# A change to a kernel

A Trainium2 kernel in Tile. Each change is traced through the code before it is run; then its result is given, and at the end why.

## The inputs

From the reference program:

~~~python
kernel_name = 'mk_gnn_resnorm_d1_gnn_r8_2c994b'
~~~

The reference program's inputs, by name, type and shape:

~~~text
x: float32 [6250, 64]
src: int32 [206250]
dst: int32 [206250]
edge_attr_64: float32 [206250, 64]
L0_gnn_u: float32 [1, 16]
L0_gnn_W1a: float32 [128, 128]
L0_gnn_b1a: float32 [128]
L0_gnn_W1b: float32 [64, 128]
L0_gnn_b1b: float32 [64]
L0_gnn_W2a: float32 [128, 128]
L0_gnn_b2a: float32 [128]
L0_gnn_W2b: float32 [64, 128]
L0_gnn_b2b: float32 [64]
L0_gnn_Wr: float32 [64, 128]
L0_gnn_br: float32 [64]
~~~

## The kernel

This version passes the check below. Parts that the changes do not touch are left out, as marked.

~~~python
from contextlib import ExitStack
import concourse.bass as bass
import concourse.tile as tile
from concourse import mybir
from concourse._compat import with_exitstack
from concourse.masks import make_identity
F32 = mybir.dt.float32
BF16 = mybir.dt.bfloat16
I32 = mybir.dt.int32
U16 = mybir.dt.uint16
AF = mybir.ActivationFunctionType
ALU = mybir.AluOpType
PSUM = bass.MemoryType.PSUM
DRAM = bass.MemoryType.DRAM
P = 128
EPS = 1e-5
GRP = 52
SUB = 4
RUNS = 4
RED = 8
# ... lines 21 to 39 left out
):
    nc = tc.nc
    N, D = x.shape
    H = w1aT.shape[1]
# ... lines 44 to 47 left out
    NS = -(-(NT + NB) // (RUNS * RED)) * RUNS * RED
    RUN = NS // RUNS
    NPAD = NS - NT
    W = D + 2
    const = ctx.enter_context(tc.tile_pool(name="const", bufs=1))
# ... lines 53 to 63 left out
    iota_i = const.tile([P, P], I32, name="iota_i")
    nc.gpsimd.iota(iota_i, pattern=[[1, P]], base=0, channel_multiplier=0)
# ... lines 66 to 69 left out
    before = const.tile([P, P], F32, name="before")
    nc.vector.tensor_scalar(before, diff_i, 0.0, None, op0=ALU.is_gt)
# ... lines 72 to 135 left out
    with tc.tile_pool(name="sort", bufs=1) as sp, tc.tile_pool(name="sort_ps", bufs=1, space=PSUM) as spp:
# ... lines 137 to 143 left out
        cnt = sp.tile([P, NB], F32, name="cnt")
# ... lines 145 to 149 left out
        ps = spp.tile([P, 2, NB], F32, name="cnt_ps")
# ... lines 151 to 172 left out
        nc.vector.scalar_tensor_tensor(pads, tiles, float(P), total, op0=ALU.mult, op1=ALU.subtract)
# ... lines 174 to 201 left out
    with (
        tc.tile_pool(name="slot", bufs=2) as slp,
        tc.tile_pool(name="slot1", bufs=1) as slp1,
        tc.tile_pool(name="orow", bufs=2) as op,
        tc.tile_pool(name="ew", bufs=3) as ew,
        tc.tile_pool(name="eps", bufs=2, space=PSUM) as eps_p,
# ... lines 208 to 292 left out
    with (
        tc.tile_pool(name="rd", bufs=3) as rp,
        tc.tile_pool(name="rd_ps", bufs=6, space=PSUM) as rpp,
    ):
        was = None
        for t0 in range(0, RUN, RED):
            rt = rp.tile([P, RUNS, RED, W], F32, name="rt")
            nc.sync.dma_start(rt, rows_v[:, :, t0 : t0 + RED, :])
            oh = rp.tile([P, RUNS, RED, P], F32, name="oh")
# ... lines 302 to 308 left out
            for j in range(RED):
                ps = rpp.tile([P, RUNS, D + 1], F32, name="sum_ps")
# ... lines 311 to 324 left out
    with (
        tc.tile_pool(name="node1", bufs=1) as n1,
        tc.tile_pool(name="nw", bufs=3) as nw,
        tc.tile_pool(name="nw_ps", bufs=2, space=PSUM) as nps,
# ... lines 329 to 350 left out
        for b0 in range(0, NB, SUB):
# ... lines 352 to 394 left out
NEAR = 8
# ... lines 396 to 402 left out
SUMS, TILES = 3, 12
# ... lines 404 to 411 left out
JOIN, QUAD, QROWS = 3, 4, 3
# ... lines 413 to 440 left out
):
    nc = tc.nc
    D, N = xT.shape
    H = w1aT.shape[1]
# ... lines 445 to 450 left out
    W = H + 2
    BLK = NG
    HALF = -(-NB // 2)
    T = BLK + 1
    TJ = T + 1
# ... lines 456 to 462 left out
    def joined(k):
        if not JOIN_FROM <= k < JOIN_TO:
            return 0
        return 2 if TWICE_FROM <= k < TWICE_TO else 1
    def direct(k):
        return BLK - JOIN * joined(k)
# ... lines 469 to 480 left out
    def quads_of(b, n):
        nodes = min(N, (b + 1) * P) - b * P
        mean = JOIN * P * nodes * (1 / N - 1 / E)
# ... lines 484 to 494 left out
    for e, n in enumerate(EPOCHS):
# ... lines 496 to 500 left out
        def top_of(b):
            nodes, mean, dev = edges_of(b, n, ep_.first)
            own = sum(own_of(b, nodes, k, JOIN * joined(k), BLK) for k in blks)
# ... lines 504 to 513 left out
        assert all(a <= b for a, b in zip(lo, ep_.low))
# ... lines 515 to 519 left out
    assert JOIN_TO == EPOCHS[0]
    def quads_top(b):
        nodes, mean, dev = quads_of(b, qep.end)
        own = sum(own_of(b, nodes, k, 0, JOIN * joined(k)) for k in range(qep.first, qep.end))
# ... lines 524 to 532 left out
    assert all(a <= b for a, b in zip(lo, qep.low))
# ... lines 534 to 536 left out
    assert min(st.at for ep_ in (*epochs, qep) for st in ep_.steps) + LATE >= TWICE_TO + LEAD
# ... lines 538 to 544 left out
    assert NE == BUFS
    const = ctx.enter_context(tc.tile_pool(name="fconst", bufs=1))
    dram = ctx.enter_context(tc.tile_pool(name="fdram", bufs=1, space=DRAM))
    buffers = [dram.tile([NB * STRIDE, W], F32, name=f"rows{i}") for i in range(BUFS)]
    for e, ep_ in enumerate(epochs):
        ep_.rows = buffers[e % BUFS]
    qep.rows = dram.tile([(NQ + NREST) * QUAD, W], F32, name="quads")
    relt = dram.tile([NGR, NG * P], BF16, name="relt")
    ytab = dram.tile([NB * P, H], F32, name="ytab")
    by_edge = ctx.enter_context(ExitStack())
    ep = by_edge.enter_context(tc.tile_pool(name="fedge", bufs=1))
    base_i = const.tile([1, NGR], I32, name="base_i")
    nc.sync.dma_start(base_i, first.rearrange("(o g) -> o g", o=1))
    rt_all = ep.tile([P, READS, RD * W], F32, name="rt")
    rts = [rt_all[:, i, :].rearrange("p (t f) -> p t f", f=W) for i in range(READS)]
    def lent(i, n):
        return rt_all.rearrange("p i f -> p (i f)")[:, i : i + n]
    src_i = lent(0, NT).bitcast(I32)
    nc.sync.dma_start(src_i[:, :HEAD], srcT[:, :HEAD])
    near_i = const.tile([P, NEAR], I32, name="near_i")
    nc.sync.dma_start(near_i[D:, :], first[:NEAR].rearrange("(o g) -> o g", o=1).to_broadcast([WIN, NEAR]))
# ... lines 566 to 573 left out
    w1x_t = const.tile([D + 1, H], F32, name="w1x_t")
# ... lines 575 to 577 left out
    mvs = const.tile([P, MV, H], F32, name="mv")
    nc.scalar.dma_start(mvs[:D], w1aT[D:, None, :].to_broadcast([D, MV, H]))
    mv = [mvs[:, i, :] for i in range(MV)]
    zT = const.tile([P, NB * P], F32, name="zT")
    near = lent(2 * NT + NG * P * 3 // 2, NEAR * WIN).rearrange("p (g w) -> p g w", w=WIN)
    nc.vector.memset(zT[:D, N:], 0.0)
    spare = lent(2 * NT + NG * P * 3 // 2 + NEAR * WIN, 3 * P).rearrange("p (i q) -> p i q", i=3)
    iota_i = spare[:, 0, :].bitcast(I32)
    nc.gpsimd.iota(iota_i, pattern=[[1, P]], base=0, channel_multiplier=0)
    diff_i = spare[:, 1, :].bitcast(I32)
    nc.gpsimd.iota(diff_i, pattern=[[1, P]], base=0, channel_multiplier=-1)
    eye_b = spare[:, 2, :]
    nc.vector.tensor_scalar(eye_b, diff_i, 0.0, BIG, op0=ALU.is_equal, op1=ALU.mult)
    ones = const.tile([P, P], F32, name="ones")
    nc.vector.memset(ones, 1.0)
    part_i = const.tile([P, 1], I32, name="part_i")
# ... lines 594 to 597 left out
    for e, ep_ in enumerate(epochs):
        ep_.tot = const.tile([P, 2 * HALF], F32, name=f"tot{e}")
    win_i = const.tile([1, NGR], I32, name="win_i")
# ... lines 601 to 603 left out
    rowidx = ep.tile([P, RING * NG], I32, name="rowidx")
    def bins(c0, c1):
        tmp_i = lent(NT, NT)[:, c0:c1].bitcast(I32)
# ... lines 607 to 611 left out
    make_identity(nc, ident)
    padrow = const.tile([P, PADT * W], F32, name="padrow")
    nc.gpsimd.memset(padrow, 0.0)
    eps = const.tile([P, 1], F32, name="eps")
    nc.gpsimd.memset(eps, EPS)
    shared = const.tile([P, QROWS * QUAD * W + JOIN * QUAD * P], F32, name="shared")
    part = const.tile([P, NB, H + 1], F32, name="part")
    with (
# ... lines 620 to 627 stand in the diff
        slp = by_slot.enter_context(tc.tile_pool(name="slot", bufs=2))
        slp1 = by_slot.enter_context(tc.tile_pool(name="slot1", bufs=1))
        slm = by_slot.enter_context(tc.tile_pool(name="joinp", bufs=4))
        orows = [op.tile([P, BLK, W + 1], F32, name=f"orow{i}") for i in range(ROWS)]
        mrows = [
            shared[:, i * QUAD * W : (i + 1) * QUAD * W].rearrange("p (r f) -> p r f", f=W) for i in range(QROWS)
        ]
        join_oh = shared[:, QROWS * QUAD * W :][:, : JOIN * QUAD * P].rearrange("p (t q) -> p t q", t=JOIN)
        for r in orows:
            nc.gpsimd.memset(r[:, :, H], 1.0)
# ... lines 638 to 640 left out
        dst_i = lent(2 * NT, NG * P)[:NGR].bitcast(I32)
# ... lines 642 to 644 left out
        at_i = const.tile([NGR, 1], I32, name="at_i")
# ... lines 646 to 661 left out
        def y_rows(b_lo, b_hi):
            for b0 in range(b_lo, b_hi, SUB):
                n = min(SUB, b_hi - b0)
                ps = hp.tile([P, SUB, H], F32, name="h_ps")
                for j in range(n):
                    b = b0 + j
                    nc.tensor.matmul(
                        ps[:, j, :], zT[: D + 1, b * P : (b + 1) * P], w1x_t, start=True, stop=True
                    )
                nc.scalar.copy(part[:, b0 : b0 + n, :H], ps[:, :n, :])
# ... lines 672 to 690 stand in the diff
                d = BLK - JOIN * joints
                nc.vector.memset(words, 1.0 + 0x3F80 * 2.0**-23)
                v = words.rearrange("p (b t) -> p b t", t=TJ)
                for c in (0, d + 1, TJ, TJ + d + 1):
                    if c % 2 == 0:
                        nc.vector.memset(v[:, :, c // 2], 1.0)
# ... lines 697 to 703 stand in the diff
        one_w = const.tile([P, P], BF16, name="one_w")
        nc.vector.memset(one_w, 1.0)
        before_w = const.tile([P, P], BF16, name="before_w")
        nc.vector.scalar_tensor_tensor(
            before_w, diff_i, 0.0, eye_b, op0=ALU.is_gt, op1=ALU.add
# ... lines 709 to 717 stand in the diff
            near_f[D:, :], near_i[D:, :], float(N - WIN), in_win[D:, :], op0=ALU.min, op1=ALU.add
        )
        none_b = const.tile([P, 2 * HALF], BF16, name="none_b")
        nc.vector.memset(none_b, 0.0)
        NBAD = 14 + 5 * NE + 2 * len(FULL) + 2 * len(FULLQ)
        bad = const.tile([P, NBAD], F32, name="bad")
        nc.vector.memset(bad, 0.0)
        early = const.tile([P, 2 * HALF], F32, name="early")
        quad_ramp = const.tile([P, QUAD, P], F32, name="quad_ramp")
        cumq = const.tile([P, 2 * HALF], F32, name="cumq")
        bases = const.tile([P, 2, 2 * HALF + 1], F32, name="bases")
        most_q = const.tile([P, 1], F32, name="most_q")
        qplace = const.tile([P, 2], F32, name="qplace")
        qidx = const.tile([P, NJOIN], I32, name="qidx")
        def join_consts():
            for g in range(QUAD):
                nc.vector.tensor_scalar(
                    quad_ramp[:, g, :], ramp, float(QUAD), BIG + g, op0=ALU.mult, op1=ALU.add
                )
            nc.vector.tensor_scalar(
                cumq, ramp[:, : 2 * HALF], float(QUAD * QSTRIDE), float(-QUAD * NQ), op0=ALU.mult, op1=ALU.add
            )
            nc.vector.memset(bases, 0.0)
            nc.vector.memset(most_q, 0.0)
            for i in range(2):
                nc.vector.tensor_scalar(qplace[:, i : i + 1], part_f, float(NQ + i * P), None, op0=ALU.add)
        def quads_now(t):
            nc.vector.scalar_tensor_tensor(
                t, ramp[:, : 2 * HALF], float(-QUAD * QSTRIDE), cumq, op0=ALU.mult, op1=ALU.add
            )
            nc.vector.tensor_scalar(t, t, float(QUAD * NQ), None, op0=ALU.add)
        def wrong(tot, tiles, sign, pool):
            for b0, b1 in ((0, NB - 1), (NB - 1, NB)):
                if tiles[b0] > 0:
                    over = pool.tile([P, NB], F32, name="over")
                    nc.vector.tensor_scalar(
                        over[:, b0:b1], tot[:, b0:b1], float(tiles[b0] * P), None, op0=sign, op1=ALU.add,
                        accum_out=bad[:, state["bad"] :][:, :1],
                    )
                    state["bad"] += 1
        def tiles_of(lo, hi_):
# ... lines 759 to 764 left out
        def bins_of(k):
            ep_ = epoch_of[k]
            c0 = k * BLK
            oh = ohs.pop(k)
            if joined(k) != joined(k - 1):
                starts_at(joined(k))
            t = TJ if joined(k) else T
            had = slp.tile([P, 2 * HALF * t], BF16, name="had", padded_shape=[P, 2 * HALF * TJ])
            by_bin = oh.rearrange("p (b t) -> p b t", t=t)
            d = direct(k)
            for t0, c, n in ((1, c0 + BLK - d, d), (d + 2, c0, BLK - d)):
                if n == 0:
                    continue
                nc.vector.tensor_tensor(
                    by_bin[:, :, t0 : t0 + n],
                    ramp[:, : 2 * HALF, None].to_broadcast([P, 2 * HALF, n]),
# ... lines 781 to 791 stand in the diff
        ohs = {}
        def carried(k):
            t, d = (TJ if joined(k) else T), direct(k)
            oh = ohs[k] = slp.tile([P, 2 * HALF * t], BF16, name="bins", padded_shape=[P, 2 * HALF * TJ])
            by_bin = oh.rearrange("p (b t) -> p b t", t=t)
            if k == epoch_of[k].first:
                nc.vector.memset(by_bin[:, :, 0], 0.0)
            elif k < JOIN_FROM:
                nc.vector.tensor_tensor(
                    by_bin[:, :, 0], hads[k - 1][:, :, BLK], ramp[:, 1:2].to_broadcast([P, 2 * HALF]), op=ALU.mult
                )
            elif joined(k) and joined(k - 1) == joined(k):
                nc.scalar.copy(by_bin[:, :, 0 : d + 2 : d + 1], hads[k - 1][:, :, d : d + 2])
                return
            else:
                nc.scalar.copy(by_bin[:, :, 0], hads[k - 1][:, :, direct(k - 1)])
            if joined(k):
                nc.scalar.copy(by_bin[:, :, d + 1], none_b)
        def counts_of(k, oh, had):
            t = oh.shape[2]
            ps = cnt
            for i in range(2):
                v = ps[:, i, : HALF * t].rearrange("p (b t) -> p b t", t=t)
                b = slice(i * HALF, (i + 1) * HALF)
                nc.tensor.matmul(v, one_w, had[:, b, :], start=True, stop=False)
                nc.tensor.matmul(v[:, :, : t - 1], before_w, oh[:, b, 1:], start=False, stop=True)
                if joined(k) == 2:
                    nc.tensor.matmul(of_first[:, i, :], one_w, had[:, b, direct(k) + 1 + JOIN], start=True, stop=True)
            return ps
        def slots(k, ps):
            ep_ = epoch_of[k]
            c0 = k * BLK
            at = (k - ep_.first) % SEG * BLK
            if at == 0:
                m = min(ep_.end - k, SEG) * BLK
                state["bin"] = slp1.tile([P, SEG * BLK], F32, name="bin_at")[:, :m]
                nc.vector.tensor_scalar(
                    state["bin"], hi[:, c0 : c0 + m], float(STRIDE), -BIG, op0=ALU.mult, op1=ALU.add
                )
            t, j0 = (TJ if joined(k) else T), JOIN * joined(k)
            n = BLK - j0
            v = ps[:, :, : HALF * t].rearrange("p i (b t) -> p i b t", t=t)
            row = slp.tile([P, T], F32, name="row")[:, :n]
# ... lines 835 to 839 left out
            nc.vector.scalar_tensor_tensor(
                rowidx[:, k % RING * BLK + j0 : (k % RING + 1) * BLK], row, BIG + STRIDE - 1,
                state["bin"][:, at + j0 : at + BLK], op0=ALU.min, op1=ALU.add,
            )
            if joined(k):
# ... lines 845 to 848 left out
            for st in ep_.steps[:-1]:
                if k + 1 == st.at:
                    full = slp1.tile([P, 2 * HALF], F32, name="full")
                    by_now(full)
                    wrong(full, st.hi, ALU.is_lt, slp)
            if k + 1 == ep_.end:
                by_now(ep_.tot)
                if (ep_.end - ep_.first) * BLK > 255:
                    most = slp.tile([P, 2 * HALF], F32, name="most")
                    nc.vector.tensor_scalar(
                        most, hads[k][:, :, n], 255.5, None, op0=ALU.is_gt, op1=ALU.add,
# ... lines 860 to 862 left out
        offs, qtot = {}, const.tile([P, 2 * HALF], F32, name="qtot")
        def quads(k, v):
            d, g = direct(k), joined(k)
            of_all = v[:, :, :, TJ - 1]
            n_i = slp1.tile([P, 2, 2, HALF], I32, name="n_i")
            nc.vector.tensor_scalar(n_i[:, 0], of_all if g == 1 else of_first, float(QUAD - 1), None, op0=ALU.add)
            if g == 2:
                nc.vector.scalar_tensor_tensor(
                    n_i[:, 1], of_all, float(2 * (QUAD - 1)), n_i[:, 0], op0=ALU.add, op1=ALU.subtract
# ... lines 872 to 874 left out
            for i in range(g):
                nc.vector.tensor_tensor_scan(
                    bases[:, i, 1:], ones[:, : 2 * HALF], n_i[:, i], 0.0, op0=ALU.mult, op1=ALU.add
                )
            for i in range(g):
                off = offs[k, i] = slm.tile([P, 2 * HALF], F32, name="off_q")
                nc.vector.scalar_tensor_tensor(
                    off, bases[:, i, : 2 * HALF], float(QUAD * P * (join_at[k] + i)), cumq, op0=ALU.add, op1=ALU.subtract
                )
                nc.vector.tensor_tensor(cumq, n_i[:, i], cumq, op=ALU.add)
                nc.vector.tensor_max(most_q, most_q, bases[:, i, 2 * HALF :])
            if g == 2:
                second = slp1.tile([P, 2, HALF], F32, name="second")
                nc.vector.tensor_tensor(
                    second, bases[:, 1, : 2 * HALF].rearrange("p (i b) -> p i b", i=2), of_first, op=ALU.subtract
                )
            at = slp1.tile([P, 2, HALF, 2 * JOIN], F32, name="at_q")
            for i in range(g):
                of = slice(i * JOIN, (i + 1) * JOIN)
                base = second if i else bases[:, 0, : 2 * HALF].rearrange("p (i b) -> p i b", i=2)
                nc.vector.tensor_tensor(
                    at[:, :, :, of], v[:, :, :, d + 1 : d + 1 + g * JOIN][:, :, :, of],
                    base[:, :, :, None].to_broadcast([P, 2, HALF, JOIN]), op=ALU.add,
                )
            nc.vector.tensor_reduce(
                z_ps[:, : g * JOIN], at[:, :, :, : g * JOIN].rearrange("p i b t -> p t i b"),
                axis=mybir.AxisListType.XY, op=ALU.max,
            )
            if k + 1 == EARLY:
                now = slp1.tile([P, 2 * HALF], F32, name="full")
                quads_now(now)
                wrong(now, qep.low, ALU.is_gt, slp)
            for st in qep.steps[:-1]:
                if k + 1 == st.at:
                    now = slp1.tile([P, 2 * HALF], F32, name="full")
                    quads_now(now)
                    wrong(now, st.hi, ALU.is_lt, slp)
            if k + 1 == qep.end:
                quads_now(qtot)
                over = slp.tile([P, 1], F32, name="over_q")
                nc.vector.tensor_scalar(
                    over, most_q, float(QUAD * P), None, op0=ALU.is_gt, op1=ALU.add,
                    accum_out=bad[:, state["bad"] :][:, :1],
                )
                state["bad"] += 1
        joins = {}
        def join_marks(k, i):
            m = joins[k, i] = (
                ohp.tile([P, TILES, P], F32, name="oh").rearrange("p t n -> p (t n)").rearrange("p (t q) -> p t q", t=JOIN)
                if i else join_oh
            )
            nc.vector.tensor_tensor(
                m, quad_ramp.rearrange("p g q -> p (g q)")[:, None, :].to_broadcast([P, JOIN, QUAD * P]),
                z_ps[:, i * JOIN : (i + 1) * JOIN, None].to_broadcast([P, JOIN, QUAD * P]), op=ALU.is_equal,
            )
        def mrow_of(k, i):
            m = rows_at[k, i]
            if m < QROWS:
                return mrows[m]
            return rt_all[:, READS - 1 - (m - QROWS), : QUAD * W].rearrange("p (r f) -> p r f", f=W)
        def join(k, i):
# ... lines 936 to 946 stand in the diff
                        done[k, f"join{i}"] = nc.tensor.matmul(
                            ps[:, j, :w], m[:, t, (g0 + j) * P : (g0 + j + 1) * P], orow[:, i * JOIN + t, :w],
                            start=t == 0, stop=t == JOIN - 1,
                        ).ins.name
                nc.scalar.copy(mrow[:, g0 : g0 + 2, :], ps[:, :, :W])
                if g0 == 0:
                    nc.scalar.copy(of, ps[:, 0, W:])
        rows_at, last_of = {}, [-9] * (QROWS + TWICE_ROWS)
        for k in range(NGR):
            for i in range(joined(k)):
                m = rows_at[k, i] = (k - TWICE_TO) % 4 * 2 + i if joined(k) == 2 else k % QROWS
                assert last_of[m] < k - LEAD
                last_of[m] = k
        ofs = {}
        def join_places(k):
            g, q = joined(k), join_at[k]
            s = slm.tile([P, 2], F32, name="s_q")[:, :g]
            hit = slp1.tile([P, 2 * HALF], F32, name="hit_q")
            for i in range(g):
                nc.vector.scalar_tensor_tensor(
                    hit, ramp[:, 1 : 2 * HALF + 1], ofs.pop((k, i)), offs.pop((k, i)), op0=ALU.is_equal, op1=ALU.mult,
                    accum_out=s[:, i : i + 1],
                )
            nc.vector.scalar_tensor_tensor(s, s, -1.0 / QUAD, qplace[:, :g], op0=ALU.mult, op1=ALU.add)
            nc.vector.tensor_scalar(
                qidx[:, q : q + g], s, float(P * q), float(NQ + NREST - 1), op0=ALU.add, op1=ALU.min
            )
        def group(g):
            rhs = rhss[g % EDGES]
            if g < NEAR:
                all_of = dst[g * NG * P : (g + 1) * NG * P].rearrange("(o e) -> o e", o=1)
                s = nc.sync.dma_start(rhs[D:, :].bitcast(I32), all_of.to_broadcast([WIN, NG * P]))
                edges(g)
                with tc.issue_after(s.ins):
# ... lines 981 to 989 left out
            with tc.issue_after(s.ins):
# ... lines 991 to 994 left out
        def columns(g, part_of=0):
            rhs, rel, _ = made[g]
            if g >= NEAR:
                of_win = rhs[D:, :].rearrange("p (h e) -> p h e", h=2)
                if part_of == 0:
                    nc.scalar.activation(of_win, rel, AF.Square, bias=from_win[D:, :])
                else:
                    nc.scalar.activation(rhs[D:, :], rhs[D:, :], AF.Relu, bias=ones[D:, :1], scale=-1.0)
                return
            if part_of == 0:
                nc.vector.tensor_tensor(
                    rhs[D:, :], rhs[D:, :].bitcast(I32), near_f[D:, g : g + 1].to_broadcast([WIN, NG * P]),
                    op=ALU.is_equal,
                )
        def window(g):
            ps = hp.tile([P, H], F32, name="h_ps")
            nc.tensor.matmul(ps[D:, :], near[: D + 1, g, :], w1x_t, start=True, stop=True)
            nc.scalar.copy(mv[g % MV][D:, :], ps[D:, :])
        made = {}
        done = {}
        def hidden(k, parts):
            orow = orows[k % ROWS]
            rhs, _, m = made[k]
            for k0, n in parts:
                ps = hp.tile([P, SUB, H], F32, name="h_ps")
                for j in range(n):
                    c = k0 + j
                    done[k, c] = nc.tensor.matmul(
                        ps[:, j, :], rhs[:, c * P : (c + 1) * P], m, start=True, stop=True
                    ).ins.name
                nc.scalar.activation(orow[:, k0 : k0 + n, :H], ps[:, :n, :], AF.Relu)
        def scatter(k):
            ep_ = epoch_of[k]
            e, orow = epochs.index(ep_), orows[k % ROWS]
            j0 = JOIN * joined(k)
            for i in range(joined(k)):
# ... lines 1031 to 1037 left out
                tc.declare_no_dep(s.ins, group="qslots", reason="each slot is written once")
                tc.add_to_no_dep_group("qslots", s.ins)
                tc.add_to_no_dep_group(f"qblock{k}", s.ins)
                scattered["q", k, i] = s.ins.name
                if k < EARLY:
                    tc.declare_no_dep(s.ins, group="qcleared", reason="no edge has these slots yet")
                if k == EARLY and i == 0:
                    for c in qcleared:
                        tc.add_manual_dep(
                            s.ins, c.name,
                            mybir.DependencyInfo(mybir.DependencyClass.Sync, mybir.DependencyReason.DATA),
                            reason="edges may have these slots",
                        )
                for j, st in enumerate(qep.steps[:-1]):
                    if st.at <= k:
                        tc.declare_no_dep(s.ins, group=f"qreads{j}", reason="later edges have later slots")
            pace = (
                {6: 9, 8: BLK - 1, 10: "join0", 12: "join1"} if j0 == 2 * JOIN
                else {j0: 9, j0 + 2: "first", 7: BLK - 1, 9: "join0", 11: "rest"}
            )
            for j in range(j0, BLK):
                t = k * BLK + j
                s = nc.gpsimd.indirect_dma_start(
# ... lines 1061 to 1064 left out
                    in_=orow[:, j, :W],
                    in_offset=None,
                )
                tc.declare_no_dep(s.ins, group=f"slots{e}", reason="each slot is written once")
                tc.add_to_no_dep_group(f"slots{e}", s.ins)
                tc.add_to_no_dep_group(f"block{k}", s.ins)
                scattered[t] = s.ins.name
                later = (min(k + LEAD, NGR - 1), pace.get(j))
                if later in done:
                    tc.add_manual_dep(
                        s.ins, done[later],
                        mybir.DependencyInfo(mybir.DependencyClass.Sync, mybir.DependencyReason.DATA),
                        reason="first-layer rows are kept ahead of the scatters",
                    )
                for i, st in enumerate(ep_.steps[:-1]):
                    if st.at <= k:
                        tc.declare_no_dep(s.ins, group=f"reads{i}", reason="later edges have later slots")
                if k < EARLY:
                    tc.declare_no_dep(s.ins, group="cleared", reason="no edge has these slots yet")
                if k == EARLY and j == 0:
                    for c in cleared:
                        tc.add_manual_dep(
                            s.ins, c.name,
                            mybir.DependencyInfo(mybir.DependencyClass.Sync, mybir.DependencyReason.DATA),
                            reason="edges may have these slots",
                        )
        cleared, qcleared, scattered = [], [], {}
        def rows_of(ep_):
            rows = ep_.rows[: NQ * QUAD] if ep_ is qep else ep_.rows
            return rows.rearrange("(b s) f -> b s f", b=NB)
        def clear(e, i):
# ... lines 1096 to 1099 left out
            for b0, b1 in parts:
# ... lines 1101 to 1103 left out
                s = nc.scalar.dma_start(
                    v[b0:b1, l * P : c * P, :].rearrange("b (p r) f -> p b (r f)", p=P),
                    padrow[:, None, : (c - l) * W].to_broadcast([P, b1 - b0, (c - l) * W]),
                )
                if e <= 0:
                    tc.declare_no_dep(s.ins, group="qslots" if e else "slots0", reason="no edge has these slots yet")
                    tc.add_to_no_dep_group("qcleared" if e else "cleared", s.ins)
                    (qcleared if e else cleared).append(s.ins)
        def read(k, st, b0, nb, t0, n):
# ... lines 1113 to 1118 left out
            if st is not st.epoch.steps[-1]:
                for j in range(st.at, k + 1):
                    tc.declare_no_dep(s.ins, group=f"{st.epoch.name}block{j}", reason="later edges have later slots")
                tc.add_to_no_dep_group(f"{st.epoch.name}reads{st.epoch.steps.index(st)}", s.ins)
            blks = range(max(st.at - 1 - LEAD, st.epoch.first), st.at)
            of = [t for b in blks for t in ([*range(b * BLK, (b + 1) * BLK)] if st.epoch.masked else [("q", b, 0), ("q", b, 1)])]
            for t in of:
                if t not in scattered:
                    continue
                tc.add_manual_dep(
                    s.ins, scattered[t],
                    mybir.DependencyInfo(mybir.DependencyClass.Sync, mybir.DependencyReason.DATA),
                    reason="edges that may have these slots",
                )
            return rt
        def nodes_of(st, reads):
            ep_ = st.epoch
            res, at_tile = ohp.tile([P, TILES, P], F32, name="oh"), 0
            for b0, nb, t0, n, rt in reads:
                node = rt[:, :, H + 1]
                nc.vector.tensor_tensor(
                    res[:, at_tile : at_tile + nb * n, :],
                    ramp[:, None, :].to_broadcast([P, nb * n, P]),
                    node[:, :, None].to_broadcast([P, nb * n, P]),
                    op=ALU.is_equal,
                )
                at_tile += nb * n
            return res
        def summed(st, reads, oh, of_bin, bins=None):
            at_tile = 0
            for b0, nb, t0, n, rt in reads:
                for j in range(nb):
                    b = b0 + j
                    if bins and b not in bins:
                        at_tile += n
                        continue
                    for t in range(n):
                        m = nc.tensor.matmul(
                            of_bin(b), oh[:, at_tile, :], rt[:, j * n + t, : H + 1],
# ... lines 1158 to 1160 left out
            return m.ins.name
        def reads_of(st):
            res, b = [], 0
            while b < NB:
                lo, hi_ = st.lo[b], st.hi[b]
                nb, c = 1, hi_ - lo
                while b + nb < NB and (st.lo[b + nb], st.hi[b + nb]) == (lo, hi_) and (nb + 1) * c <= RD and nb < SUMS:
# ... lines 1168 to 1171 left out
        def groups_of(st):
            res, bins_, tiles = [], 0, 0
            for b, nb, t0, n in reads_of(st):
                c = nb * (st.hi[b] - st.lo[b])
                if t0 == st.lo[b]:
                    if not res or bins_ + nb > SUMS or tiles + c > TILES:
# ... lines 1178 to 1188 left out
        def mark():
            if issued:
                g = issued.pop(0)
                g.oh = nodes_of(g.st, g.reads)
                marked.append(g)
        def collect(n):
            while len(totals) > n:
                g = totals.pop(0)
                to = part[:, g.b0 : g.b0 + g.nb, :]
                if g.st is steps[0]:
                    nc.scalar.copy(to, g.ps[:, : g.nb, :])
                else:
                    nc.vector.tensor_add(to, to, g.ps[:, : g.nb, :])
        def sum_first(k):
# ... lines 1203 to 1209 stand in the diff
        def sum_rest(k, g):
            if g.nb > len(g.half):
                done[k, "rest"] = summed(
                    g.st, g.reads, g.oh, lambda b: g.ps[:, b - g.b0, :], range(g.half.stop, g.b0 + g.nb)
                )
            totals.append(g)
            mark()
            collect(1)
# ... lines 1218 to 1236 left out
        assert max(clears) < EPOCHS[0] and 5 + 2 * CLEAR <= EARLY
        nq = zT
        xr = const.tile([P, NB, D], F32, name="xr")
        def centred(w):
            n = w.shape[0]
            mean = slp.tile([P, 1], F32, name="mean")[:n]
            nc.vector.tensor_reduce(mean, w, axis=mybir.AxisListType.X, op=ALU.add)
            nc.vector.tensor_scalar(mean, mean, -1.0 / D, None, op0=ALU.mult)
            nc.vector.tensor_scalar(w, w, mean, None, op0=ALU.add)
        def nodes_ahead(b0):
            n = min(SUB, NB - b0)
            cols = slice(b0 * P, (b0 + n) * P)
            qp = hp.tile([P, SUB * P], F32, name="h_ps")
            nc.tensor.matmul(qp[:, : n * P], w2x_t, zT[: D + 1, cols], start=True, stop=True)
            xp = hp.tile([P, 2, SUB, D], F32, name="h_ps")
            for j in range(n):
                b = slice((b0 + j) * P, (b0 + j + 1) * P)
                nc.tensor.matmul(xp[:, 0, j, :], zT[: D + 1, b], wrx_t, start=True, stop=True)
            nc.vector.tensor_scalar(nq[:, cols], qp[:, : n * P], -1.0, None, op0=ALU.mult)
            nc.scalar.copy(xr[:, b0 : b0 + n, :], xp[:, 0, :n, :])
            for j in range(n):
                b = slice((b0 + j) * P, (b0 + j + 1) * P)
# ... lines 1259 to 1268 left out
        for g in range(3):
            made[g] = group(g)
# ... lines 1271 to 1275 left out
        for k, ep_ in enumerate(epoch_of):
            if k + 3 < NGR:
                made[k + 3] = group(k + 3)
            due = len(issued) + len(marked) + len(to_issue)
            to_issue += groups_at[k]
            nc.scalar.copy(orows[k % ROWS][:, :, H + 1], lo[:, k * BLK : (k + 1) * BLK])
            if joined(k):
                n = JOIN * joined(k)
                nc.scalar.activation(
                    orows[k % ROWS][:, :n, H + 2], hi[:, k * BLK : k * BLK + n], AF.Identity, bias=ones[:, :1]
                )
            for i in range(joined(k)):
# ... lines 1288 to 1302 left out
            if k + 2 < NEAR:
                window(k + 2)
            if k == NEAR - 6:
# ... lines 1306 to 1310 left out
            if joined(k - 1):
                join_places(k - 1)
            if k == NEAR - 5:
                nc.sync.dma_start(src_i[:, HEAD:], srcT[:, HEAD:])
            if k == NEAR - 2:
# ... lines 1316 to 1318 left out
            if k == 1:
                wn1b, wn2b = load(w1b, "wn1b"), load(w2b, "wn2b")
                b1b_c, b2b_c = column(b1b, "b1b_c"), column(b2b, "b2b_c")
                w2x_t = const.tile([D + 1, H], F32, name="w2x_t")
# ... lines 1323 to 1329 left out
            if k == 4:
                wps = hp.tile([P, P], F32, name="h_ps")
# ... lines 1332 to 1334 left out
                wps = hp.tile([P, D], F32, name="h_ps")
# ... lines 1336 to 1340 left out
                nc.vector.tensor_scalar(nwzz_t, wzz_t, -1.0, None, op0=ALU.mult)
                wps = hp.tile([P, H + D], F32, name="h_ps")
                nc.tensor.matmul(wps[D : D + 1, :H], b1b_c, w2m_t, start=True, stop=True)
                nc.tensor.matmul(wps[D : D + 1, H:], b2b_c, wrz_t, start=True, stop=True)
                nc.vector.tensor_add(w2x_t[D:, :], w2x_t[D:, :], wps[D : D + 1, :H])
# ... lines 1346 to 1391 left out
        with tc.tile_pool(name="nw", bufs=6) as nw:
# ... lines 1393 to 1407 left out
                    tr = hp.tile([P, SUMS * P], F32, name="h_ps")
# ... lines 1409 to 1413 left out
                    p1 = hp.tile([P, SUMS * P], F32, name="h_ps")[:, : self.nb * P]
# ... lines 1415 to 1417 left out
                    p3 = hp.tile([P, SUMS, D], F32, name="h_ps")
# ... lines 1419 to 1480 left out
def kernel(**inputs):
# ... lines 1482 to 1516 left out
    with tile.TileContext(nc) as tc:
        with tc.tile_pool(name="flag", bufs=1) as fp:
# ... lines 1519 to 1526 left out
~~~

## The check

Each version is built for the chip and then run in the instruction-level simulator with its race detector on. The run must end, and the outputs must be finite and agree with the reference within bounds. A version can fail by a data race, a semaphore race, a deadlock, NaN or inf, wrong values, a read of memory that it has not written, or a refusal by the build. The simulator fills memory that was never written with NaN and refuses most reads of bytes that still belong to an earlier tile. Tile gives a tile its slot at its first write; tiles of one tag take their slots in the order in which the code first writes them, while other ready work may be reordered; a deadlock over slots is found when the kernel is built.

## Change 1, to the kernel above

~~~diff
--- before.py
+++ after.py
@@ -620,8 +620,7 @@
         tc.tile_pool(name="orow", bufs=1) as op,
         tc.tile_pool(name="oh", bufs=3) as ohp,
         tc.tile_pool(name="slotp", bufs=1, space=PSUM) as slpp,
-        tc.tile_pool(name="sps", bufs=2, space=PSUM) as spp,
-        tc.tile_pool(name="hps", bufs=4, space=PSUM) as hp,
+        tc.tile_pool(name="hps", bufs=5, space=PSUM) as hp,
     ):
         by_slot = ctx.enter_context(ExitStack())
         rp = by_slot.enter_context(tc.tile_pool(name="rhs", bufs=1))
@@ -672,19 +671,14 @@
                 if b0 + n == NB or (b0 + n) % (4 * SUB) == 0:
                     c0 = b0 // (4 * SUB) * (4 * SUB)
                     nc.scalar.dma_start(yv[:, c0 : b0 + n, :], part[:, c0 : b0 + n, :H])
-        cnt = slpp.tile([P, 2, 512], F32, name="cnt_ps")
-        room = HALF * TJ + HALF
-        ramp_b = const.tile([P, P], BF16, name="ramp_b")
-        nc.vector.tensor_copy(ramp_b, iota_i)
-        nc.vector.tensor_copy(cnt[:, 1, room : room + P // 2], ramp_b.bitcast(F32))
-        ramp = cnt[:, 1, room : room + P // 2].bitcast(BF16)
+        steady = slpp.tile([P, 512], F32, name="ramp")
+        ramp = steady[:, :P]
+        nc.vector.tensor_copy(ramp, iota_i)
         from_win = const.tile([P, 1], F32, name="from_win")
         nc.vector.tensor_scalar(from_win, part_f, -1.0, float(D), op0=ALU.mult, op1=ALU.add)
-        in_win = const.tile([P, 1], F32, name="in_win")
+        in_win = steady[:, P : P + 1]
         nc.vector.tensor_scalar(in_win, part_f, float(-D), None, op0=ALU.add)
-        RUN = 14
-        words = cnt[:, 0, room : room + RUN // 2 * TJ]
-        room += RUN // 2 * TJ
+        words = steady[:, P + 2 : P + 2 + HALF * TJ]
         on = words.bitcast(BF16)
         def starts_at(joints):
             if joints:
@@ -697,7 +691,7 @@
                     else:
                         nc.vector.memset(v.bitcast(I32)[:, :, c // 2], 0x3F80)
             else:
-                v = words[:, : RUN * T // 2]
+                v = words[:, : HALF * T]
                 nc.vector.memset(v, 1.0 + 0x3F80 * 2.0**-23)
                 nc.vector.memset(v.rearrange("p (b t) -> p b t", t=T // 2)[:, :, 0], 1.0)
         starts_at(0)
@@ -709,9 +703,9 @@
         )
         state = {"rt": 0, "bad": 3}
         bins(0, HEAD)
-        near_f = cnt[:, 1, HALF * TJ + HALF + P // 2 :][:, :NEAR]
-        z_ps = cnt[:, 0, room : room + 2 * JOIN]
-        assert room + 2 * JOIN <= 512
+        cnt = slpp.tile([P, 2, 512], F32, name="cnt_ps")
+        near_f = cnt[:, 1, 448 : 448 + NEAR]
+        z_ps = steady[:, P + 2 + HALF * TJ :][:, : 2 * JOIN]
         of_first = cnt[:, :, HALF * TJ : HALF * TJ + HALF]
         assert T % 2 == 0 and TJ % 2 == 1
         nc.vector.tensor_scalar(
@@ -781,11 +775,7 @@
                     hi[:, None, c : c + n].to_broadcast([P, 2 * HALF, n]),
                     op=ALU.is_equal,
                 )
-            for b0 in range(0, 2 * HALF, RUN):
-                some = slice(b0 * t, min(b0 + RUN, 2 * HALF) * t)
-                nc.vector.tensor_tensor_scan(
-                    had[:, some], on[:, : some.stop - some.start], oh[:, some], 0.0, op0=ALU.mult, op1=ALU.add
-                )
+            nc.vector.tensor_tensor_scan(had, on[:, : 2 * HALF * t], oh, 0.0, op0=ALU.mult, op1=ALU.add)
             oh, had = (v.rearrange("p (b t) -> p b t", t=t) for v in (oh, had))
             hads[k] = had
             return oh, had
@@ -936,11 +926,7 @@
             orow, mrow, m = orows[k % ROWS], mrow_of(k, i), joins.pop((k, i))
             of = ofs[k, i] = slm.tile([P, 1], F32, name="of_q")
             for g0 in range(0, QUAD, 2):
-                if joined(k) == 2:
-                    ps = spp.tile([P, SUMS, H + 1], F32, name="sum_ps").rearrange("p b f -> p (b f)")
-                    ps = ps[:, : 2 * (W + 1)].rearrange("p (j f) -> p j f", j=2)
-                else:
-                    ps = hp.tile([P, 2, W + 1], F32, name="h_ps")
+                ps = hp.tile([P, 2, W + 1], F32, name="h_ps")
                 for j in range(2):
                     w = W + 1 if g0 + j == 0 else W
                     for t in range(JOIN):
@@ -1203,7 +1189,7 @@
             if not marked:
                 mark()
             g = marked.pop(0)
-            g.ps = spp.tile([P, SUMS, H + 1], F32, name="sum_ps")
+            g.ps = hp.tile([P, SUMS, H + 1], F32, name="h_ps")
             g.half = range(g.b0, g.b0 + -(-g.nb // 2))
             done[k, "first"] = summed(g.st, g.reads, g.oh, lambda b: g.ps[:, b - g.b0, :], g.half)
             return g
~~~

### Trace

1. The hunks in order.
 - Pools: `sps` (2 buffers) goes and `hps` rises from 4 to 5.
 - Constants: the `cnt` tile is created later. A new one-bank tile `steady` (tag "ramp") holds `ramp` as F32 in columns 0..127, `in_win` in column 128 and `words` from column 130. `ramp_b`, `room` and `RUN` go.
 - `starts_at`: the no-joint branch covers `HALF * T` words instead of `RUN * T // 2`.
 - `near_f` moves to `cnt[:, 1, 448:456]`, and `z_ps` moves to `steady` after `words`.
 - `bins_of`: one scan replaces the loop of 14-bin scans.
 - `join`: every join takes its PSUM tile from `hp`.
 - `sum_first`: `g.ps` becomes an "h_ps" tile.

2. PSUM space. Before: `cnt` [P, 2, 512] F32 is 4096 bytes, or 2 banks; with 2 for `sps` and 4 for `hps` that is 8. After: `steady` 1, `cnt` 2, `hps` 5, again 8. The Trainium skill gives eight 2 KiB banks per partition, so the space is exactly used.
 The tag "h_ps" must stay one bank. `[P, SUB, H]` already shares that tag. `[P, SUMS, H + 1]` was one bank under `sps`, since 2 + 2 + 4 had to fit in 8. The join shape `[P, 2, W + 1]` was already in `hp` for single joins. No tag grows past a bank.

3. Does everything fit in `steady`? `assert T % 2 == 0 and TJ % 2 == 1` makes BLK odd. The `pace` keys reach 12, which suggests BLK = 13, T = 14 and TJ = 15.
 The old assertion `room + 2 * JOIN <= 512` reads 16·HALF + 7·15 + 6 <= 512, so HALF <= 25. The new end is 130 + 15·HALF + 6, which at HALF = 25 is 511. It fits.
 `near_f` at 448 must clear `of_first`, which ends at 16·HALF = 400. Counts use columns 0..374 and `of_first` uses 375..399, so 448..455 is apart from both.

4. The pattern in `words`. Is every bf16 element that the scan reads written, and are the resets in place?
 Without joints, `v = words[:, : HALF * T]` gives 350 words, or 700 bf16. The memset writes 0x3F803F80, two bf16 ones. Splitting by T // 2 = 7 gives 50 groups, one per bin, and each first word becomes 1.0, whose low half is 0. Element 0 of every bin is therefore a reset.
 With joints the memset covers all 375 words, viewed as 25 groups of 15, two bins each. For c = 0 and even c the low half becomes 0. For odd c such as TJ = 15, word 7 becomes 0x3F80: low half one, high half zero, so element 15 resets. All 750 elements are written.
 These writes are 4-byte, as VectorE memsets into PSUM must be.

5. The single scan: `had, on[:, : 2 * HALF * t], oh`. At that line `oh` and `had` are still the two-dimensional tiles; the rearrange follows. Lengths are 700 or 750 on all operands.
 Old runs started at bin boundaries with initial 0.0. The reset at each bin's first element gives the same values across bin 13 to bin 14. The last bin ends at 699 or 749.
 `on` begins at byte 520 and ends at most at 2020, inside one bank. It is the only PSUM tensor input; `oh` is in SBUF.

6. Does another VectorE instruction now take two PSUM tensors? The skill says the second would read as zeros.
 `bins_of` compares `ramp` with `hi`, which comes from the edge data and was already paired with a PSUM `ramp`. `quads_now` pairs it with `cumq`, `nodes_of` with `rt`, and `join_places` with an `offs` tile, all in SBUF. `join_marks` pairs `quad_ramp` in SBUF with `z_ps`.
 The one new PSUM operand is `in_win[D:, :]`, in the scalar place of the `near_f` instruction. Its tensor input `near_i` is SBUF, and pointer scalars do not count. Both operand kinds are legal.

7. Write before read under the new names. `tensor_copy(ramp, iota_i)` comes first, then the `in_win` tensor_scalar, then `starts_at(0)`. `near_f` is written after `cnt` is created and before `columns`. `z_ps` is filled by the tensor_reduce in `quads` before `join_marks`.
 `quad_ramp` and `cumq` now read F32 integers 0..127, the same values as the bf16 ones. No printed line still names `ramp_b`, `RUN` or `room` in this function. Left-out lines cannot be judged.

8. Can a matmul disturb vector data? `counts_of` writes only to `cnt`. A `start=True` matmul clears written-bits over the bank, not data, so `near_f` survives. TensorE never writes `steady`, so `ramp`, `words` and `z_ps` now share a bank only with VectorE accesses in the printed lines. This removes a sharing with the count matmuls rather than adding one.

9. Slots of "h_ps". Can the shared five lock up? `sum_first` takes a slot; `sum_rest` appends to `totals`, and `collect(1)` leaves one uncollected. In code order two sums can be held at once: the one left over and the new one. `hidden`, `window` and `join` each take a tile, fill it and have ScalarE drain it in the next lines, so they need one at a time. Two plus one is below five.
 If slots went round instead, could a `hidden` tile wait for a held sum? Its release is the `nc.scalar.copy` or `tensor_add` in `collect`, which needs only `g.ps` and `part`. Neither depends on the waiting tile by its data; whether the issue order lets the release run ahead of that tile is not settled here.

10. The manual dependencies. `scatter` waits on `done[later, ...]` only when `later in done`, so each edge points back to an instruction already emitted. `done[k, "join0"]` and "first" are still matmul names. A join reads `orow` and `m`, neither of which waits on a held sum. These edges form no cycle with step 9.
 `nodes_ahead` takes `qp` and `xp` together, and at the tail the node stages take `tr`, `p1` and `p3`. Two held sums plus two is four. How many stages overlap in the tail is in left-out lines, so that count stays open.

11. Accumulation inside a `g.ps` bank. The accumulate flags sit in an unchanged, left-out line; the tile is still a whole bank to itself with the same bin columns. Moving it to `hp` gives no other group that bank while it lives.

12. Weighing. No certain fault was found. Bounds, resets, operand rules and first writes all close. The riskiest new access is the held `g.ps` in the shared "h_ps" slots. `collect(1)` bounds it to two sums against five slots. A deadlock in the unprinted tail is the main remaining risk, followed by an unseen use of a removed name. The forecast is a pass.

Verdict before the run: it passes the check (chance of passing: 73 in 100).

### Result

The version passed the check. It also gave the right result on a Trainium2 chip.

## Why change 1 passed

A near version failed with a data race:

~~~text
RaceCondition: Single-core race (core 0)
READ(had_237) without proper synchronization with prior op WRITE(had_237) which is DVE instruction #23, but this READ is only synchronized with DVE instructions through #8.
Prior Instruction I-239 : DVE TensorScalarPtr wait:S[DVE_49]>=22 out=[dt.bfloat16@had_237_set:[[750, 128], [1, 196]]] in=[dt.bfloat16@cnt_ps_162_set+800:[[2048, 128], [1, 196]], 0, dt.bfloat16@bins_235_set:[[750, 128], [1, 196]]] op0=AluOpType.mult reverse0=False op1=AluOpType.add reverse1=False apply_transpose=False is_tensor_scalar_addr=False is_scalar_tensor_tensor=True is_tensor_tensor_scan=True negate_second_output=False 
[cut]
~~~

From that version to this one (the hunks that bear on the fault; 12 others are left out):

~~~diff
--- before.py
+++ after.py
@@ -673,38 +672,27 @@
                     c0 = b0 // (4 * SUB) * (4 * SUB)
                     nc.scalar.dma_start(yv[:, c0 : b0 + n, :], part[:, c0 : b0 + n, :H])
-        cnt = slpp.tile([P, 2, 512], F32, name="cnt_ps")
-        def fixed(s):
-            tc.add_to_no_dep_group("fixed", s.ins)
-            tc.declare_no_dep(s.ins, group="counted", reason="what is fixed and what is counted lie apart")
-        def counted(s):
-            tc.add_to_no_dep_group("counted", s.ins)
-            tc.declare_no_dep(s.ins, group="fixed", reason="what is fixed and what is counted lie apart")
-        room = HALF * TJ + HALF
-        ramp_b = const.tile([P, P], BF16, name="ramp_b")
-        nc.vector.tensor_copy(ramp_b, iota_i)
-        fixed(nc.vector.tensor_copy(cnt[:, 1, room : room + P // 2], ramp_b.bitcast(F32)))
-        ramp = cnt[:, 1, room : room + P // 2].bitcast(BF16)
+        steady = slpp.tile([P, 512], F32, name="ramp")
+        ramp = steady[:, :P]
+        nc.vector.tensor_copy(ramp, iota_i)
         from_win = const.tile([P, 1], F32, name="from_win")
         nc.vector.tensor_scalar(from_win, part_f, -1.0, float(D), op0=ALU.mult, op1=ALU.add)
-        in_win = const.tile([P, 1], F32, name="in_win")
+        in_win = steady[:, P : P + 1]
         nc.vector.tensor_scalar(in_win, part_f, float(-D), None, op0=ALU.add)
-        RUN = 14
-        words = cnt[:, 0, room : room + RUN // 2 * TJ]
-        room += RUN // 2 * TJ
+        words = steady[:, P + 2 : P + 2 + HALF * TJ]
         on = words.bitcast(BF16)
         def starts_at(joints):
             if joints:
                 d = BLK - JOIN * joints
-                fixed(nc.vector.memset(words, 1.0 + 0x3F80 * 2.0**-23))
+                nc.vector.memset(words, 1.0 + 0x3F80 * 2.0**-23)
                 v = words.rearrange("p (b t) -> p b t", t=TJ)
                 for c in (0, d + 1, TJ, TJ + d + 1):
                     if c % 2 == 0:
-                        fixed(nc.vector.memset(v[:, :, c // 2], 1.0))
+                        nc.vector.memset(v[:, :, c // 2], 1.0)
                     else:
-                        fixed(nc.vector.memset(v.bitcast(I32)[:, :, c // 2], 0x3F80))
+                        nc.vector.memset(v.bitcast(I32)[:, :, c // 2], 0x3F80)
             else:
-                v = words[:, : RUN * T // 2]
-                fixed(nc.vector.memset(v, 1.0 + 0x3F80 * 2.0**-23))
-                fixed(nc.vector.memset(v.rearrange("p (b t) -> p b t", t=T // 2)[:, :, 0], 1.0))
+                v = words[:, : HALF * T]
+                nc.vector.memset(v, 1.0 + 0x3F80 * 2.0**-23)
+                nc.vector.memset(v.rearrange("p (b t) -> p b t", t=T // 2)[:, :, 0], 1.0)
         starts_at(0)
         one_w = const.tile([P, P], BF16, name="one_w")
@@ -782,15 +770,11 @@
                 if n == 0:
                     continue
-                fixed(nc.vector.tensor_tensor(
+                nc.vector.tensor_tensor(
                     by_bin[:, :, t0 : t0 + n],
                     ramp[:, : 2 * HALF, None].to_broadcast([P, 2 * HALF, n]),
                     hi[:, None, c : c + n].to_broadcast([P, 2 * HALF, n]),
                     op=ALU.is_equal,
-                ))
-            for b0 in range(0, 2 * HALF, RUN):
-                some = slice(b0 * t, min(b0 + RUN, 2 * HALF) * t)
-                fixed(nc.vector.tensor_tensor_scan(
-                    had[:, some], on[:, : some.stop - some.start], oh[:, some], 0.0, op0=ALU.mult, op1=ALU.add
-                ))
+                )
+            nc.vector.tensor_tensor_scan(had, on[:, : 2 * HALF * t], oh, 0.0, op0=ALU.mult, op1=ALU.add)
             oh, had = (v.rearrange("p (b t) -> p b t", t=t) for v in (oh, had))
             hads[k] = had
@@ -820,8 +804,8 @@
                 v = ps[:, i, : HALF * t].rearrange("p (b t) -> p b t", t=t)
                 b = slice(i * HALF, (i + 1) * HALF)
-                counted(nc.tensor.matmul(v, one_w, had[:, b, :], start=True, stop=False))
-                counted(nc.tensor.matmul(v[:, :, : t - 1], before_w, oh[:, b, 1:], start=False, stop=True))
+                nc.tensor.matmul(v, one_w, had[:, b, :], start=True, stop=False)
+                nc.tensor.matmul(v[:, :, : t - 1], before_w, oh[:, b, 1:], start=False, stop=True)
                 if joined(k) == 2:
-                    counted(nc.tensor.matmul(of_first[:, i, :], one_w, had[:, b, direct(k) + 1 + JOIN], start=True, stop=True))
+                    nc.tensor.matmul(of_first[:, i, :], one_w, had[:, b, direct(k) + 1 + JOIN], start=True, stop=True)
             return ps
         def slots(k, ps):
~~~

The easiest place to break is the scan's handover to the counting matmuls: `tensor_tensor_scan(had, ...)` on VectorE, then `nc.tensor.matmul(v, one_w, had[:, b, :], ...)` on TensorE. Both instructions are plain here, so Tile records the read of `had` after its write and places the wait.

The near version wrapped them: `fixed(...)` around the scan, `counted(...)` around the matmuls, each group declared free of dependence on the other. The stated reason covered only `cnt`, whose fixed and counted columns lie apart. But the exemption is by instruction, so the true edge through `had` went too. The message shows it: the prior write is the first 14-bin scan, 14·14 = 196 elements, reading `cnt_ps` at +800, and the reader is synchronised only through DVE #8, while the write is #23. The reader is cut off; likely a `counted` matmul. That rule follows from code and message together.

The kernel before the change had the same scans and matmuls unwrapped, so tracked edges protected it. This version gets the independence from storage instead: `steady` holds `ramp` and `words`, `cnt` holds the counts, and no edge between these scans and matmuls is waived. Values hold because each bin's first element of `on` is zero.

The trace in hindsight. Steps 4, 5 and 8 decided it: resets at every bin, one bank for `on`, and `steady` apart from the counts. The message's +800 bf16 elements is F32 column 400, so HALF is 25, and `had` rows of 750 confirm TJ = 15; the sums 511, 2020, 350 and 375 recount. One clause of step 10 is false: it says that neither `orow` nor `m` waits on a held sum. For `i` = 1, `m` is a tile of tag "oh", which shares three slots with the masks of `nodes_of`, and a mask's slot is freed only by the matmuls into `g.ps`. `orow` is rewritten only after earlier scatters, which may wait on `done[later, "first"]`. The absence of a cycle rests on the edges pointing back, as that step also says, together with enough slots for the tiles held at once. The trace never traced `had` from the scan to the matmuls, the edge the near version lost. Steps 10 and 11 left the tail's tile overlap and the accumulate flags to left-out lines, and BLK = 13 in step 3 began as a guess. The pass settles the slot deadlock doubt for this build and shows no removed name was still needed.

To carry over. When instructions on two engines are exempted from dependence because they touch separate parts of one tile, list every other tile they share, since in this case the exemption also dropped the write-to-read edge on `had`. Where a change splits that tile instead, check that those other edges remain tracked.
